# A change to a kernel

A Trainium2 kernel in raw Bass. Each change is traced through the code before it is run; then its result is given, and at the end why.

## The inputs

From the reference program:

~~~python
kernel_name = 'mk_adaln_d4_jaxref_r8_fcd7f0'
~~~

The reference program's inputs, by name, type and shape:

~~~text
L0_attn_hidden_states: float32 [2, 1024, 128]
L0_attn_W_in: float32 [512, 128]
L0_attn_conv_w: float32 [256, 1, 4]
L0_attn_conv_b: float32 [256]
L0_attn_W_x: float32 [40, 256]
L0_attn_W_dt: float32 [256, 8]
L0_attn_b_dt: float32 [256]
L0_attn_W_out: float32 [128, 256]
L0_attn_A_log: float32 [256, 16]
L0_attn_D: float32 [256]
L0_ffn_w_gate: float32 [352, 128]
L0_ffn_w_up: float32 [352, 128]
L0_ffn_w_down: float32 [128, 352]
L0_c: float32 [2, 128]
L0_wmod: float32 [128, 768]
L1_attn_W_q: float32 [128, 128]
L1_attn_b_q: float32 [128]
L1_attn_W_k: float32 [128, 128]
L1_attn_b_k: float32 [128]
L1_attn_W_v: float32 [128, 128]
L1_attn_b_v: float32 [128]
L1_attn_W_o: float32 [128, 128]
L1_attn_b_o: float32 [128]
L1_ffn_weight: float32 [128, 128]
L1_ffn_aux_weight1: float32 [128, 128]
L1_ffn_aux_weight2: float32 [128, 128]
L1_ffn_bias: float32 [128]
L1_c: float32 [2, 128]
L1_wmod: float32 [128, 768]
L2_attn_w_qkv: float32 [128, 384]
L2_attn_w_out: float32 [128, 128]
L2_ffn_gate_w: float32 [8, 128]
L2_ffn_wi_gate: float32 [8, 512, 128]
L2_ffn_wi_up: float32 [8, 512, 128]
L2_ffn_wo: float32 [8, 128, 512]
L2_c: float32 [2, 128]
L2_wmod: float32 [128, 768]
L3_attn_Wq: float32 [128, 128]
L3_attn_Wk: float32 [128, 128]
L3_attn_Wv: float32 [128, 128]
L3_attn_Wo: float32 [128, 128]
L3_attn_lambda_q1: float32 [8]
L3_attn_lambda_k1: float32 [8]
L3_attn_lambda_q2: float32 [8]
L3_attn_lambda_k2: float32 [8]
L3_attn_ln_w: float32 [16]
L3_attn_ln_b: float32 [16]
L3_ffn_gate_w: float32 [128, 8]
L3_ffn_w1: float32 [8, 128, 512]
L3_ffn_w2: float32 [8, 512, 128]
L3_c: float32 [2, 128]
L3_wmod: float32 [128, 768]
~~~

## The kernel

This version passes the check below. Parts that the changes do not touch are left out, as marked.

~~~python
from contextlib import ExitStack
import numpy as np
import concourse.bass as bass
from concourse import mybir
ALU = mybir.AluOpType
ACT = mybir.ActivationFunctionType
F32 = mybir.dt.float32
BF16 = mybir.dt.bfloat16
U32 = mybir.dt.uint32
I32 = mybir.dt.int32
AX_X = mybir.AxisListType.X
P = 128
D = 128
B, S = 2, 1024
NTOK = B * S
NT = NTOK // P
TPB = S // P
CH = 512
NCH = NTOK // CH
TPC = CH // P
CPB = S // CH
NL = 4
LN_EPS = 1e-5
DI, DS, DTR, KC = 256, 16, 8, 4
ET = DI // P
FI, FB = 352, 16
# ... lines 27 to 30 left out
NH, DH = 16, 8
# ... lines 32 to 35 left out
LAMBDA_INIT = 0.8 - 0.6 * float(np.exp(-0.3 * 12))
L3_SCORE = float(D3) ** -0.25
L3_EPS = 1e-8
# ... lines 39 to 46 stand in the diff
class Tally:
    def __init__(self, sem):
        self.sem, self.n = sem, 0
    def up(self):
        self.n += 1
        return self.sem, 1
    def now(self):
        return self.sem, self.n
# ... lines 55 to 57 left out
def _program(nc, A, out, top):
    def sem(name):
        return top.enter_context(nc.semaphore(name))
    def sb(name, shape, dt=F32, ctx=top):
        return ctx.enter_context(nc.sbuf_tensor("sb_" + name, shape, dt))
    pe, dv, ac, gp, sp = nc.tensor, nc.vector, nc.scalar, nc.gpsimd, nc.sync
    ps = top.enter_context(nc.psum_tensor("ps", [P, 8, CH], F32))
    x = sb("x", [P, NT, D])
    hT = sb("hT", [P, NTOK])
    xn = sb("xn", [P, NT, D])
    ident = sb("ident", [P, P])
# ... lines 69 to 71 left out
    silc = sb("silc", [P, NL, B])
    stats = sb("stats", [P, NT, 6])
    meanvar = sb("meanvar", [P, NT, 2])
# ... lines 75 to 81 stand in the diff
    l1_rows3 = sb("l1_rows3", [96, 4 * D], BF16)
    l1_sel3 = sb("l1_sel3", [96, P], BF16)
    f0_ctx = ExitStack()
# ... lines 85 to 92 left out
    ld = {}
    def load(grp, pairs):
        if grp not in ld:
            ld[grp] = (sem("ld_" + grp), 16 * len(pairs))
        for dst, src in pairs:
            sp.dma_start(dst, src).then_inc(ld[grp][0], 16)
    def load_weights(grp, names):
        load(grp, [(w[n][:], A[n]) for n in names])
    v_step, a_step, g_step = Tally(sem("v_step")), Tally(sem("a_step")), Tally(sem("g_step"))
# ... lines 102 to 115 left out
    def x_ready(e, stage):
        e.wait_ge(ln_stat, NCH * (stage + 1))
    def deviations(stage, c):
        ts = slice(c * TPC, (c + 1) * TPC)
        gp.wait_ge(ln_stat, NCH * stage + c + 1)
        gp.tensor_scalar(rstd[:, ts], meanvar[:, ts, 1], LN_EPS, None, ALU.add).then_inc(*g_step.up())
        gp.wait_ge(*g_step.now())
        gp.tensor_tensor(rstd[:, ts], rstd[:, ts], half[:, ts], ALU.pow).then_inc(ln_rstd, 1)
    def normalise(stage, c):
        dv.wait_ge(ln_rstd, NCH * stage + c + 1)
# ... lines 126 to 129 left out
    def close_chunk(stage, c):
        dv.wait_ge(x_new, NCH * stage + c + 1)
# ... lines 132 to 136 left out
    def normalised(e, stage, c):
        e.wait_ge(ln_xn, NCH * stage + c + 1)
# ... lines 139 to 155 left out
    def fp4(src, dst, rows, nb, tmp, small):
# ... lines 157 to 159 left out
        blk = lambda a: a.rearrange("p (k i) -> p k i", i=FB)
        wide = lambda a: a.unsqueeze(2).to_broadcast([rows, nb, FB])
        dv.tensor_reduce(sc, blk(src), AX_X, ALU.max, apply_absolute_value=True).then_inc(*v_step.up())
# ... lines 163 to 173 left out
        dv.tensor_tensor(blk(v), blk(src), wide(rs), ALU.mult).then_inc(*v_step.up())
        yield
        dv.wait_ge(*v_step.now())
        dv.tensor_scalar(e.bitcast(U32), v.bitcast(U32), 0x7F800000, None, ALU.bitwise_and).then_inc(*v_step.up())
# ... lines 178 to 187 left out
        dv.tensor_tensor(v, v, e, ALU.subtract).then_inc(*v_step.up())
# ... lines 189 to 201 left out
    def sync_start():
        load("x", [(x[:], A["x"])])
        load("ident", [(ident[:], A["ident"])])
        for grp in ("mod", "f0", "l0"):
            load_weights(grp, [n for n in w if n.split("_")[1] == grp])
        load_weights("rest", [n for grp in ("l1", "l2", "f2", "l3") for n in w if n.split("_")[1] == grp])
        sp.dma_start(A["moe_y"].rearrange("(b p) r -> p b r", p=P),
                     A["c_f2_zero"].unsqueeze(1).to_broadcast([P, 2 * NT, D])).then_inc(moe_filled, 16)
    def scalar_start():
        ac.wait_ge(*ld["mod"])
        ac.activation(silc[:], w["c_mod_c"][:], ACT.Silu).then_inc(*a_step.up())
        ac.wait_ge(mod_mm, MOD_F)
        ac.activation(modF[:].rearrange("p l j b -> p (l j b)"), ps[:, 4, 0:NL * 4 * B], ACT.Copy).then_inc(mod_act, 1)
# ... lines 215 to 218 left out
        ac.activation(mod0[:, 0].rearrange("p b d -> p (b d)"), ps[:, 5, 0:B * D], ACT.Copy).then_inc(mod_act, 1)
# ... lines 220 to 223 left out
        ac.activation(twice, g_ps, ACT.Abs, scale=2.0).then_inc(mod_act, 1)
# ... lines 225 to 251 left out
    def tensor_gates():
        pe.wait_ge(mod_act, ACT_MOD0)
        rows = [(l, b, part) for l in range(NL) for part in (2, 5) for b in range(B)]
# ... lines 255 to 282 left out
    def layer0_mixer(ctx):
# ... lines 284 to 412 left out
        def tensor_scan():
# ... lines 414 to 423 left out
            def c_row(k, i):
                b, n = divmod(k, DS)
                row, hf = (DS + n, i) if i < CPB else (n, CPB - 1)
# ... lines 427 to 741 left out
    def gpsimd_layer1_constants():
        rows, wo = w["w_l1_rows"], w["w_l1_o"]
# ... lines 744 to 752 left out
        for r0 in (0, 32, 64):
            gp.memset(l1_sel3[r0:r0 + 1, :], 1.0)
        for r0, rest in ((32, 1), (64, 2)):
# ... lines 756 to 765 left out
    def layer0_ffn(ctx):
        G = TPC
        EARLY = (B - 1) * CPB
        NG = NT // G
        tmp = sb("f0_tmp", [P, 2, G * FI], ctx=ctx)
# ... lines 771 to 779 left out
        x_tr, xq, gu, silu, hid = sem("f0_xtr"), sem("f0_xq"), sem("f0_gu"), sem("f0_silu"), sem("f0_hid")
# ... lines 781 to 851 left out
        def tensor():
# ... lines 853 to 896 left out
            def keep_busy(at):
                pe.wait_ge(*at)
                for _ in range(3):
                    pe.matmul(ps[:, 0, 0:FI], ident[:], wguT[:, 0, :], start=True, stop=True)
# ... lines 901 to 963 left out
    def layer1_mixer(ctx):
        wq, wkv, wf, bq = w["w_l1_q"], w["w_l1_kv"], w["w_l1_ffn"], w["w_l1_bq"]
        decc, decr, blk = w["c_l1_decc"], w["c_l1_decr"], w["c_l1_blk"]
# ... lines 967 to 1199 left out
    def load_late(stage, groups):
        x_ready(sp, stage)
        for grp, names in groups:
            for name in names:
                w[name] = sb("s" + name, list(A[name].shape), A[name].dtype, ctx=last_ctx)
            load_weights(grp, names)
# ... lines 1206 to 1238 left out
    def layer2_mixer(ctx):
# ... lines 1240 to 1242 left out
        R = 9 * DH
        HG = 4
# ... lines 1245 to 1278 left out
        turns = [([(k - 1 - i, i) for i in (2, 1, 0) if 0 <= k - 1 - i < len(units)], k if k < len(units) else None)
# ... lines 1280 to 1282 left out
        for splits, _ in turns:
# ... lines 1284 to 1294 left out
        def order():
# ... lines 1296 to 1330 left out
            at_max, at_out, s_max, s_out = 0.0, 0.0, 0, 0
            gen_max, gen_out = maxima(0), None
            while s_out < NSET:
                if s_max < NSET and at_max < (at_out if gen_out else s_out) + LEAD:
                    step, at = next(gen_max)
# ... lines 1336 to 1344 left out
                step, at = next(gen_out)
# ... lines 1346 to 1358 left out
        for step in steps:
# ... lines 1360 to 1371 left out
        def tensor():
# ... lines 1373 to 1391 left out
            def maxima(n, s, group):
# ... lines 1393 to 1413 left out
                elif group[0] == "all":
                    _, t, _, key = group
                    for h in range(HG):
                        m = score(h // 2, h % 2 * 256, 256, h, t, key, True, True)
                else:
                    _, t, _, key, width, pair = group
# ... lines 1420 to 1423 left out
            for step in steps:
# ... lines 1425 to 1433 left out
                elif kind == "score":
                    _, _, qc, kt, h, q0, width = step
# ... lines 1436 to 1442 left out
                elif kind == "pv":
                    _, _, qc, kt, width = step
# ... lines 1445 to 1486 left out
        def scalar():
# ... lines 1488 to 1502 left out
            for step in steps:
                kind = step[0]
                if kind == "score":
                    _, s, qc, kt, h, q0, width = step
# ... lines 1507 to 1527 left out
        def vector():
# ... lines 1529 to 1546 left out
            def reduce_group(n, s, group):
                z, b0 = s % 2, n % 2 * 2
                blocks = ps[:, b0:b0 + 2, :].rearrange("p k (h n) -> p k h n", h=HG)
                if group[0] == "diagonals":
                    _, ta, tb = group
                    dst, src = mxp[:, z, 0, :, ta:tb + 1:tb - ta].rearrange("p h t -> p t h"), blocks
                elif group[0] in ("first", "tail"):
                    step = 1 if group[0] == "first" else 2
                    dst, src = mxp[:, z, 0:step + 1:step, :, group[1]], blocks
                elif group[0] == "all":
                    _, t, part_, _ = group
                    dst = mxp[:, z, part_, :, t]
                    src = ps[:, b0:b0 + 2, :].rearrange("p k (h n) -> p (k h) n", h=2)
                else:
                    _, t, part_, _, width, pair = group
# ... lines 1562 to 1615 left out
        def gpsimd():
# ... lines 1617 to 1643 left out
            for step in steps:
# ... lines 1645 to 1649 left out
                elif step[0] == "score" and step[4] == HG - 1:
                    _, _, qc, kt, _, _, _ = step
# ... lines 1652 to 1664 left out
        def sync():
# ... lines 1666 to 1671 left out
            def stack(s):
# ... lines 1673 to 1680 left out
                for a in range(3):
                    rows = slice(a * 3 * DH, (a + 1) * 3 * DH)
                    src = spill[0, h0:h0 + HG].rearrange("g d r n -> (d r) g n")[:, :, b * S:(b + 1) * S]
                    sp.dma_start(qs[i][rows], src).then_inc(stacked[i], 16)
                    for d in range(3):
                        rows = slice((a * 3 + d) * DH, (a * 3 + d + 1) * DH)
# ... lines 1687 to 1709 left out
    def layer3_mixer(ctx):
# ... lines 1711 to 1819 left out
        def vector():
# ... lines 1821 to 1830 left out
            def softmax(b):
# ... lines 1832 to 1836 left out
                wide = stf.unsqueeze(2).to_broadcast([P, TPB * 2 * H3, H3])
# ... lines 1838 to 1840 left out
                dv.tensor_reduce(stf, scf, AX_X, ALU.max).then_inc(soft, 1)
                dv.wait_ge(soft, n + 1)
                dv.tensor_tensor(scf, scf, wide, ALU.subtract).then_inc(soft, 1)
                dv.wait_ge(exped, EXP0 + b + 2)
                dv.tensor_reduce(stf, scf, AX_X, ALU.add).then_inc(soft, 1)
# ... lines 1846 to 1851 left out
                dv.tensor_tensor(scf, scf, wide, ALU.mult).then_inc(soft, 1)
# ... lines 1853 to 1855 left out
            def summed(dst, src, n):
                dv.wait_ge(prod_v, n)
                dv.tensor_reduce(dst, src, AX_X, ALU.add).then_inc(sum_v, 1)
# ... lines 1859 to 1902 left out
            for b in range(B):
# ... lines 1904 to 1909 left out
                dv.tensor_reduce(ss, xf(b), AX_X, ALU.add).then_inc(*v_step.up())
# ... lines 1911 to 1913 left out
            for b in range(B):
# ... lines 1915 to 1918 left out
                dv.tensor_tensor(af(b), af(b), ss.unsqueeze(2).to_broadcast([P, n, E3]), ALU.mult).then_inc(*v_step.up())
                dv.wait_ge(*v_step.now())
                dv.wait_ge(lam_v, LAM)
                dv.tensor_tensor(af(b), af(b), lb[:, 0, :].unsqueeze(1).to_broadcast([P, n, E3]), ALU.mult).then_inc(*v_step.up())
                dv.wait_ge(*v_step.now())
                dv.tensor_tensor(xf(b), af(b), lb[:, 1, :].unsqueeze(1).to_broadcast([P, n, E3]), ALU.add).then_inc(mixed, 1)
            project_vector(1, 6)
        def gpsimd():
            def pool_sums(src, dst):
                gp.tensor_tensor(src[:, :, 0:4], src[:, :, 0:4], src[:, :, 4:8], ALU.add).then_inc(*g_step.up())
                gp.wait_ge(*g_step.now())
                gp.tensor_tensor(src[:, :, 0:2], src[:, :, 0:2], src[:, :, 2:4], ALU.add).then_inc(*g_step.up())
                gp.wait_ge(*g_step.now())
                gp.tensor_tensor(dst, src[:, :, 0], src[:, :, 1], ALU.add).then_inc(sum_g, 1)
            gp.wait_ge(*ld["rest"])
# ... lines 1934 to 1964 left out
    rt_mm, rt_exp, rt_w, rt_ohb = sem("rt_mm"), sem("rt_exp"), sem("rt_w"), sem("rt_ohb")
    rt_owner, rt_at, rt_lo, rt_hi, rt_hot, rt_tables = (sem("rt_owner"), sem("rt_at"), sem("rt_lo"), sem("rt_hi"),
# ... lines 1967 to 1973 stand in the diff
    y_scaled, y_pair, y_gated = sem("moe_yscaled"), sem("moe_ypair"), sem("moe_ygated")
    MM_RANK, MM_TABLE = NCH + 1, NCH + 2
    def experts(ctx, l, gw, w_in, w_up, w_out, func, capacity, loads):
        nth = l - 2
        stage = 2 * l + 1
        mod_nth = 5 + 3 * nth
        gated_up = w_up is not None
# ... lines 1981 to 1990 stand in the diff
        td = sb(tag + "td", [P, NT], ctx=ctx)
        oh = sb(tag + "oh", [P, 2, NE, NT], BF16, ctx=ctx)
        run = sb(tag + "run", [P, 2, NE, NT], BF16, ctx=ctx)
        keep = sb(tag + "keep", [P, 2, NE, NT], ctx=ctx)
# ... lines 1995 to 2019 stand in the diff
        r0 = (NCH + 2) * nth
        lgp = lambda t: ps[:, 4 + t // TPC, t % TPC * NE:(t % TPC + 1) * NE]
# ... lines 2022 to 2028 stand in the diff
            for c in range(NCH):
                dv.wait_ge(rt_mm, r0 + c + 1)
# ... lines 2031 to 2038 left out
            for k in range(2):
                dv.tensor_tensor(oh[:, k].rearrange("p e t -> p t e"), iota[:].unsqueeze(1).to_broadcast([P, NT, NE]),
                                 idx[:, :, k].unsqueeze(2).to_broadcast([P, NT, NE]), ALU.is_equal).then_inc(rt_ohb, 1)
# ... lines 2042 to 2045 left out
            dv.tensor_tensor(td[:], top8[:, :, 1], top8[:, :, 0], ALU.subtract).then_inc(*v_step.up())
            td_at.append(v_step.now())
        def vector_weights():
            dv.wait_ge(rt_exp, nth + 1)
            dv.tensor_scalar(tw[:, :, 0], td[:], 1.0, None, ALU.add).then_inc(*v_step.up())
            dv.wait_ge(*v_step.now())
            dv.reciprocal(tw[:, :, 0], tw[:, :, 0]).then_inc(*v_step.up())
            dv.wait_ge(*v_step.now())
            dv.tensor_tensor(tw[:, :, 1], tw[:, :, 0], td[:], ALU.mult).then_inc(rt_w, 1)
        def vector_slots():
            rank = ps[:, 4, 0:n2].rearrange("p (k e t) -> p k e t", k=2, e=NE)
            total = ps[:, 5, 0:2 * NE].rearrange("p (k e) -> p k e", k=2)
            dv.wait_ge(rt_mm, r0 + MM_RANK)
            if capacity:
                dv.tensor_scalar(cnt[:, 0:2, :], total, float(capacity), None, ALU.min).then_inc(*v_step.up())
            else:
# ... lines 2062 to 2084 stand in the diff
            dv.tensor_tensor(pos[:], rank, base[:].unsqueeze(3).to_broadcast([P, 2, NE, NT]), ALU.add).then_inc(*v_step.up())
            dv.wait_ge(*v_step.now())
# ... lines 2087 to 2103 stand in the diff
            dv.wait_ge(*v_step.now())
            dv.tensor_scalar(sblk[:], slot[:], 1.0 / P, -1.0 / P - 0.5 + 0.5 / P, ALU.mult, ALU.add).then_inc(*v_step.up())
            dv.wait_ge(*v_step.now())
            dv.tensor_scalar(sblk[:], sblk[:], ROUND, None, ALU.add).then_inc(*v_step.up())
            dv.wait_ge(*v_step.now())
            dv.tensor_scalar(sblkb[:], sblk[:], ROUND, None, ALU.subtract).then_inc(*v_step.up())
# ... lines 2110 to 2117 stand in the diff
                for hf in range(2):
                    t0 = hf * HT
# ... lines 2120 to 2130 stand in the diff
            dv.tensor_scalar(tmp[:], hi, float(NT) + 0.5, float(-NT), ALU.is_gt, ALU.mult).then_inc(*v_step.up())
            at_tmp = v_step.now()
            dv.tensor_scalar(row[:], hi, 0.0, float(NOWHERE), ALU.is_equal, ALU.mult).then_inc(*v_step.up())
            at_row = v_step.now()
            dv.wait_ge(*at_lo)
            dv.tensor_scalar(tok[:], lo, -1.0, 0.0, ALU.add, ALU.max).then_inc(*v_step.up())
            dv.wait_ge(*at_tmp)
            dv.wait_ge(*v_step.now())
            dv.tensor_tensor(tok_i[:], tok[:], tmp[:], ALU.add).then_inc(rt_tables, 1)
            dv.wait_ge(*at_row)
# ... lines 2141 to 2152 stand in the diff
            def turned(c):
                normalised(pe, stage, c)
                for t in range(TPC):
                    i = pe.transpose(ps[:, c, t * P:(t + 1) * P], xn[:, c * TPC + t, :], ident[:])
                i.then_inc(ln_tr, 1)
            pe.wait_ge(*ld["rest"])
            def routed(c):
                features(pe, mod_nth, c)
                for t in range(c * TPC, (c + 1) * TPC):
                    i = pe.matmul(lgp(t), hT[:, t * P:(t + 1) * P], gw[:], start=True, stop=True)
                i.then_inc(rt_mm, 1)
            def back_to_rows(c):
                for t in range(TPC):
                    i = pe.transpose(ps[:, c, t * P:(t + 1) * P], hT[:, c * CH + t * P:c * CH + (t + 1) * P], ident[:])
# ... lines 2167 to 2180 left out
            pe.matmul(ps[:, 5, 0:2 * NE], w["c_f2_ones"][:], run[:, :, :, NT - 1].rearrange("p k e -> p (k e)"),
                      start=True, stop=True).then_inc(rt_mm, 1)
            for c in range(1, NCH):
                back_to_rows(c)
            for k in range(2):
                pe.wait_ge(rt_lo, 2 * nth + k + 1)
                pe.wait_ge(rt_hi, 2 * nth + k + 1)
# ... lines 2188 to 2200 stand in the diff
                if c == NCH - 2:
                    rows_evacuated(0)
            for c in range(1, NCH):
                rows_evacuated(c)
            ac.wait_ge(*td_at[0])
            ac.activation(td[:], td[:], ACT.Exp).then_inc(rt_exp, 1)
            ac.wait_ge(*ld["f2c"])
            for k in range(2):
                ac.wait_ge(rt_at, 2 * nth + k + 1)
                ac.activation(at_blk[:, k, :, 0, :], in_blk[:, k], ACT.Copy, scale=w["c_f2_ids"][:, 2 * NT:2 * NT + 1]).then_inc(rt_lo, 1)
        def sync_rows():
# ... lines 2212 to 2315 stand in the diff
                            .rearrange("(p t) d -> p t d", t=NT)[:, t0:t1, :]).then_inc(y_back[c], 16)
        def scalar_sums():
            for c in range(NCH):
                ac.wait_ge(rt_w, nth + 1)
                ac.wait_ge(y_back[c], 32 * (nth + 1))
                for t in range(c * TPC, (c + 1) * TPC):
                    i = ac.activation(rows[:, 0, t, :], rows[:, 0, t, :], ACT.Copy, scale=tw[:, t, 0:1])
                i.then_inc(y_scaled, 1)
        def gpsimd_sums():
            for c in range(NCH + 1):
                if c < NCH:
                    b = c * CH // S
                    y0 = rows[:, 0, c * TPC:(c + 1) * TPC, :]
                    gp.wait_ge(y_pair, NCH * nth + c + 1)
                    gp.tensor_tensor(y0, y0, gate[:, l, 1, b, :].unsqueeze(1).to_broadcast([P, TPC, D]), ALU.mult).then_inc(y_gated, 1)
                if l + 1 < NL and c > 0:
                    gp.wait_ge(y_gated, NCH * nth + min(c + 1, NCH))
                    deviations(stage + 1, c - 1)
        def vector_sums():
            def pair(c):
                dv.wait_ge(y_scaled, NCH * nth + c + 1)
                for t in range(c * TPC, (c + 1) * TPC):
                    i = dv.scalar_tensor_tensor(rows[:, 0, t, :], rows[:, 1, t, :], tw[:, t, 1:2], rows[:, 0, t, :], ALU.mult, ALU.add)
                i.then_inc(y_pair, 1)
            pair(0)
            for c in range(NCH):
                ts = slice(c * TPC, (c + 1) * TPC)
                if c + 1 < NCH:
                    pair(c + 1)
                dv.wait_ge(y_gated, NCH * nth + c + 1)
# ... lines 2346 to 2353 stand in the diff
        gpsimd_tables()
        tensor_routing()
        scalar_routing()
# ... lines 2357 to 2380 stand in the diff
        layer3_mixer(ctx)
    with ExitStack() as ctx:
        experts(ctx, 3, w["w_l3_gw"], w["w_f3_in"], None, w["w_f3_out"], ACT.Gelu, None, ("f3",))
# ... lines 2384 to 2388 left out
    for grp in ld:
        sp.wait_ge(*ld[grp])
    sp.wait_ge(stored, 16 * NCH)
    last_ctx.close()
def laid_out(inp):
# ... lines 2394 to 2436 left out
    freq = (f(1.0) / f(10000.0) ** (np.arange(0, DH, 2, dtype=f) / f(DH))).astype(f)
    ang = (np.arange(S, dtype=f)[:, None] * freq[None, :]).astype(f)
# ... lines 2439 to 2441 left out
    later = np.triu(np.ones((P, P)), 1) * NEG
# ... lines 2443 to 2445 left out
    out["w_f2_in"] = np.ascontiguousarray(inp["L2_ffn_wi_gate"].transpose(2, 0, 1))
    out["w_f2_up"] = np.ascontiguousarray(inp["L2_ffn_wi_up"].transpose(2, 0, 1))
# ... lines 2448 to 2454 stand in the diff
    W = {n: inp["L3_attn_" + n] for n in ("Wq", "Wk", "Wv")}
    pair = np.arange(D).reshape(-1, 2)[:, ::-1].reshape(-1)
# ... lines 2457 to 2461 left out
    freq = (f(1.0) / f(10000.0) ** (np.arange(0, D3, 2, dtype=f) / f(D3))).astype(f)
    ang = np.repeat((np.arange(S, dtype=f)[:, None] * freq[None, :]).astype(f), 2, 1)
    sign = np.tile(np.array([-1.0, 1.0], f), D3 // 2)
    tab = np.stack([np.cos(ang), np.sin(ang) * sign], 1).astype(f)
    out["c_l3_rope"] = np.ascontiguousarray(tab.reshape(TPB, P, 2, D3).transpose(1, 0, 2, 3))
# ... lines 2467 to 2485 left out
~~~

## The check

Each version is built for the chip and then run in the instruction-level simulator with its race detector on. The run must end, and the outputs must be finite and agree with the reference within bounds. A version can fail by a data race, a semaphore race, a deadlock, NaN or inf, wrong values, a read of memory that it has not written, or a refusal by the build. The simulator fills memory that was never written with NaN and refuses most reads of bytes that still belong to an earlier tile. The race detector takes semaphore waits and drains, with what follows from them, as order. Queue order serves between TensorE's matmuls and transposes, except in the row-tile case below; on another engine it does not order a compute instruction's write after an earlier compute instruction's read, whatever the distance. It also counts as data races, when nothing orders them, two engines on one PSUM bank and 32-partition quadrant, reads included; two matmuls from different row tiles of one tiling mode into one bank and quadrant; and two Pool instructions in which different Q7 cores both read or both write the same 16 partitions, the cores being counted from each operand's start partition. A wait on an engine's compute instruction covers its earlier compute instructions. Most reads of SBUF or PSUM bytes last written under another tensor's name are refused, padding included.

## Change 1, to the kernel above

~~~diff
--- before.py
+++ after.py
@@ -39,8 +39,9 @@
 NE, FE = 8, 512
 FT = FE // P
 CAPACITY = 320
-NBLK = (2 * NTOK + NE * (P - 1)) // P
-NBUF, QBUF = 3, 6
+NSLOT = 2 * NTOK // P
+NPASS = NSLOT + NE - 1
+NBUF, QBUF, XBUF = 3, 6, 16
 LEAD = 1.3
 NOWHERE = 1 << 20
 ROUND = 1.5 * 2.0 ** 23
@@ -75,7 +76,7 @@
     half = sb("half", [P, NT])
     rstd = sb("rstd", [P, NT])
     w = {}
-    late = ("w_f2_in", "w_f2_up", "w_f2_out", "c_f2_zero", "c_f2_iota", "c_f2_ids", "c_f2_block")
+    late = ("w_f2_in", "w_f2_up", "w_f2_out", "c_f2_zero", "c_f2_iota", "c_f2_ids", "c_f2_pass")
     for name in A:
         if name[:2] in ("w_", "c_") and name.split("_")[1] not in ("mod", "f3") and name not in late:
             w[name] = sb("s" + name, list(A[name].shape), A[name].dtype)
@@ -1967,7 +1968,7 @@
                                                         sem("rt_hot"), sem("rt_tables"))
     rows_tr, rows_out, h_put = sem("moe_rtr"), sem("moe_rout"), sem("moe_put")
     s_in = [sem(f"moe_in{j}") for j in range(QBUF)]
-    s_out = [sem(f"moe_out{j}") for j in range(NBUF)]
+    s_out = sem("moe_out")
     s_tr, s_x, s_up, s_act, s_gated = sem("moe_tr"), sem("moe_x"), sem("moe_up"), sem("moe_act"), sem("moe_gated")
     s_wu, s_wd, s_dn, s_y = sem("moe_wu"), sem("moe_wd"), sem("moe_dn"), sem("moe_y")
     y_back = [sem(f"moe_back{c}") for c in range(NCH)]
@@ -1981,10 +1982,10 @@
         h_rows, ysum = A["moe_h"], A["moe_y"]
         tag = f"f{l}_"
         rows = sb(tag + "rows", [P, 2, NT, D], ctx=ctx)
+        y_all = rows[:].rearrange("p k t d -> p (k t) d")
+        xr = hT[:].rearrange("p (z n) -> p z n", z=XBUF)
         in_q = sb(tag + "inq", [P, QBUF, D], ctx=ctx)
-        xT = sb(tag + "xT", [P, NBUF, P], ctx=ctx)
         hid = sb(tag + "hid", [P, NBUF, FE], ctx=ctx)
-        yb = sb(tag + "yb", [P, NBUF, D], ctx=ctx)
         top8 = sb(tag + "top", [P, NT, NE], ctx=ctx)
         idx = sb(tag + "idx", [P, NT, NE], U32, ctx=ctx)
         tw = sb(tag + "tw", [P, NT, 2], ctx=ctx)
@@ -1995,25 +1996,34 @@
         kept = sb(tag + "kept", [P, 2, NE, NT], ctx=ctx)
         pos = sb(tag + "pos", [P, 2, NE, NT], ctx=ctx)
         cnt = sb(tag + "cnt", [P, 3, NE], ctx=ctx)
-        blk = sb(tag + "blk", [P, 4, NE], ctx=ctx)
+        ones = sb(tag + "ones", [P, NE], ctx=ctx)
+        cum = sb(tag + "cum", [P, NE], ctx=ctx)
+        edge = sb(tag + "edge", [P, 2, NE], ctx=ctx)
+        ends = sb(tag + "ends", [P, NE], ctx=ctx)
+        jump = sb(tag + "jump", [P, 3, NE - 1], ctx=ctx)
         base = sb(tag + "base", [P, 2, NE], ctx=ctx)
-        cmp_ = sb(tag + "cmp", [1, NBLK, NE], ctx=ctx)
-        ofb = sb(tag + "ofb", [1, NBLK], ctx=ctx)
+        past_end = sb(tag + "pend", [P, NPASS, NE - 1], ctx=ctx)
+        jumps = sb(tag + "jumps", [P, 2, NPASS, NE - 1], ctx=ctx)
+        ofp = sb(tag + "ofp", [P, 4, NPASS], ctx=ctx)
+        block_f = sb(tag + "blockf", [P, NPASS], ctx=ctx)
+        mask = sb(tag + "mask", [P, 2, NPASS], ctx=ctx)
         slot = sb(tag + "slotf", [P, 2, NT], ctx=ctx)
-        owner = sb(tag + "owner", [1, NBLK], I32, ctx=ctx)
+        owner = sb(tag + "owner", [1, NPASS], I32, ctx=ctx)
+        x_at = sb(tag + "xat", [1, NPASS], I32, ctx=ctx)
+        y_at = sb(tag + "yat", [1, NPASS], I32, ctx=ctx)
         sblk = sb(tag + "sblk", [P, 2, NT], ctx=ctx)
         sblkb = sb(tag + "sblkb", [P, 2, NT], BF16, ctx=ctx)
         off = sb(tag + "soff", [P, 2, NT], BF16, ctx=ctx)
-        in_blk = sb(tag + "inblk", [P, 2, NT, NBLK], BF16, ctx=ctx)
-        at_blk = sb(tag + "atblk", [P, 2, NT, 2, NBLK], BF16, ctx=ctx)
+        in_blk = sb(tag + "inblk", [P, 2, NT, NSLOT], BF16, ctx=ctx)
+        at_blk = sb(tag + "atblk", [P, 2, NT, 2, NSLOT], BF16, ctx=ctx)
         shared = sb(tag + "shared", [P, 4 * FE], ctx=ctx)
         own = shared[:].rearrange("p (z n f) -> p z n f", z=2, n=2)
-        ids = sb(tag + "idsf", [P, 2, NBLK], ctx=ctx)
-        row = sb(tag + "row", [P, NBLK], ctx=ctx)
-        tok = sb(tag + "tok", [P, NBLK], ctx=ctx)
-        tmp = sb(tag + "tmp", [P, NBLK], ctx=ctx)
-        row_i = sb(tag + "rowi", [P, NBLK], I32, ctx=ctx)
-        tok_i = sb(tag + "toki", [P, NBLK], I32, ctx=ctx)
+        ids = sb(tag + "idsf", [P, 2, NSLOT], ctx=ctx)
+        row = sb(tag + "row", [P, NSLOT], ctx=ctx)
+        tok = sb(tag + "tok", [P, NSLOT], ctx=ctx)
+        tmp = sb(tag + "tmp", [P, NSLOT], ctx=ctx)
+        row_i = sb(tag + "rowi", [P, NSLOT], I32, ctx=ctx)
+        tok_i = sb(tag + "toki", [P, NSLOT], I32, ctx=ctx)
         at_off = shared[:].bitcast(BF16).rearrange("p (k t n) -> p k t n", k=2, t=NT)
         n2 = 2 * NT * NE
         HT = NT // 2
@@ -2022,7 +2032,7 @@
         def vector_router():
             iota = w["c_l0_iota"]
             dv.memset(keep[:], 1.0).then_inc(*v_step.up())
-            dv.memset(blk[:, 3, :], 1.0).then_inc(*v_step.up())
+            dv.memset(ones[:], 1.0).then_inc(*v_step.up())
             dv.wait_ge(*v_step.now())
             dv.memset(keep[:, :, :, 0:1], 0.0).then_inc(*v_step.up())
             at_keep = v_step.now()
@@ -2062,23 +2072,13 @@
                 dv.tensor_copy(cnt[:, 0:2, :], total).then_inc(*v_step.up())
             dv.wait_ge(*v_step.now())
             dv.tensor_tensor(cnt[:, 2, :], cnt[:, 0, :], cnt[:, 1, :], ALU.add).then_inc(*v_step.up())
-            dv.wait_ge(*v_step.now())
-            dv.tensor_scalar(blk[:, 0, :], cnt[:, 2, :], 1.0 / P, (P - 1) / P - 0.5 + 0.5 / P,
-                             ALU.mult, ALU.add).then_inc(*v_step.up())
-            at_blocks = v_step.now()
+            at_count = v_step.now()
             if capacity:
                 dv.scalar_tensor_tensor(kept[:], rank, float(capacity), oh[:], ALU.is_le, ALU.mult).then_inc(*v_step.up())
-            dv.wait_ge(*at_blocks)
-            dv.tensor_scalar(blk[:, 0, :], blk[:, 0, :], ROUND, None, ALU.add).then_inc(*v_step.up())
-            dv.wait_ge(*v_step.now())
-            dv.tensor_scalar(blk[:, 0, :], blk[:, 0, :], ROUND, None, ALU.subtract).then_inc(*v_step.up())
-            dv.wait_ge(*v_step.now())
-            dv.tensor_tensor_scan(blk[:, 2, :], blk[:, 3, :], blk[:, 0, :], 0.0, ALU.mult, ALU.add).then_inc(*v_step.up())
-            at_last.append(v_step.now())
-            dv.wait_ge(*v_step.now())
-            dv.tensor_tensor(blk[:, 1, :], blk[:, 2, :], blk[:, 0, :], ALU.subtract).then_inc(*v_step.up())
-            dv.wait_ge(*v_step.now())
-            dv.tensor_scalar(base[:, 0, :], blk[:, 1, :], float(P), float(P), ALU.mult, ALU.add).then_inc(*v_step.up())
+            dv.wait_ge(*at_count)
+            dv.tensor_tensor_scan(cum[:], ones[:], cnt[:, 2, :], 0.0, ALU.mult, ALU.add).then_inc(*v_step.up())
+            dv.wait_ge(*v_step.now())
+            dv.scalar_tensor_tensor(base[:, 0, :], cum[:], float(P), cnt[:, 2, :], ALU.add, ALU.subtract).then_inc(*v_step.up())
             dv.wait_ge(*v_step.now())
             dv.tensor_tensor(base[:, 1, :], base[:, 0, :], cnt[:, 0, :], ALU.add).then_inc(*v_step.up())
             dv.wait_ge(*v_step.now())
@@ -2087,17 +2087,61 @@
             dv.tensor_tensor(pos[:], pos[:], (kept if capacity else oh)[:], ALU.mult).then_inc(*v_step.up())
             dv.wait_ge(*v_step.now())
             dv.tensor_reduce(slot[:], pos[:].rearrange("p k e t -> p k t e"), AX_X, ALU.add).then_inc(*v_step.up())
-        def vector_owner():
-            wide_e = blk[0:1, 2, :].unsqueeze(1).to_broadcast([1, NBLK, NE])
-            wide_b = w["c_f2_block"][:].unsqueeze(2).to_broadcast([1, NBLK, NE])
-            dv.wait_ge(*at_last[0])
-            dv.tensor_tensor(cmp_[:], wide_e, wide_b, ALU.is_le).then_inc(*v_step.up())
-            dv.wait_ge(*v_step.now())
-            dv.tensor_reduce(ofb[:], cmp_[:], AX_X, ALU.add).then_inc(*v_step.up())
-            dv.wait_ge(*v_step.now())
-            dv.tensor_scalar(ofb[:], ofb[:], float(NE - 1), None, ALU.min).then_inc(*v_step.up())
-            dv.wait_ge(*v_step.now())
-            dv.tensor_copy(owner[:], ofb[:]).then_inc(rt_owner, 1)
+        def vector_passes():
+            wide = [P, NPASS, NE - 1]
+            dv.tensor_scalar(edge[:, 0, :], base[:, 0, :], 1.0 / P, -1.5 + 0.5 / P, ALU.mult, ALU.add)
+            dv.tensor_scalar(edge[:, 1, :], cum[:], 1.0 / P, (P - 1) / P - 0.5 + 0.5 / P,
+                             ALU.mult, ALU.add).then_inc(*v_step.up())
+            dv.wait_ge(*v_step.now())
+            dv.tensor_scalar(edge[:], edge[:], ROUND, None, ALU.add).then_inc(*v_step.up())
+            dv.wait_ge(*v_step.now())
+            dv.tensor_scalar(edge[:], edge[:], ROUND, None, ALU.subtract).then_inc(*v_step.up())
+            dv.wait_ge(*v_step.now())
+            dv.tensor_tensor(ends[:], edge[:, 1, :], edge[:, 0, :], ALU.subtract).then_inc(*v_step.up())
+            dv.tensor_tensor(jump[:, 0, :], edge[:, 1, 0:NE - 1], edge[:, 0, 1:], ALU.subtract).then_inc(*v_step.up())
+            dv.wait_ge(*v_step.now())
+            dv.tensor_tensor_scan(ends[:], ones[:], ends[:], 0.0, ALU.mult, ALU.add).then_inc(*v_step.up())
+            dv.wait_ge(*v_step.now())
+            dv.tensor_tensor(past_end[:], ends[:, 0:NE - 1].unsqueeze(1).to_broadcast(wide),
+                             w["c_f2_pass"][:].unsqueeze(2).to_broadcast(wide), ALU.is_le).then_inc(*v_step.up())
+            at_past = v_step.now()
+            dv.wait_ge(*at_past)
+            dv.tensor_reduce(ofp[:, 0], past_end[:], AX_X, ALU.add).then_inc(*v_step.up())
+            at_owner = v_step.now()
+            dv.tensor_tensor(jumps[:, 0], past_end[:], jump[:, 0:1, :].to_broadcast(wide), ALU.mult).then_inc(*v_step.up())
+            at_jumps = v_step.now()
+            dv.wait_ge(*at_owner)
+            dv.tensor_copy(owner[:], ofp[0:1, 0]).then_inc(rt_owner, 1)
+            dv.wait_ge(*at_jumps)
+            dv.tensor_reduce(ofp[:, 1], jumps[:, 0], AX_X, ALU.add).then_inc(*v_step.up())
+            dv.wait_ge(*v_step.now())
+            dv.tensor_tensor(block_f[:], w["c_f2_pass"][:], ofp[:, 1], ALU.subtract).then_inc(*v_step.up())
+            at_block.append(v_step.now())
+        def vector_places():
+            dv.wait_ge(*at_block[0])
+            dv.tensor_copy(x_at[:], block_f[0:1]).then_inc(*v_step.up())
+            dv.tensor_scalar(y_at[:], block_f[0:1], float(NSLOT - 1), None, ALU.min).then_inc(*v_step.up())
+            dv.wait_ge(*v_step.now())
+            dv.tensor_scalar(x_at[:].bitcast(U32), x_at[:].bitcast(U32), XBUF - 1, None,
+                             ALU.bitwise_and).then_inc(rt_owner, 1)
+        def vector_masks():
+            wide = [P, 2, NPASS, NE - 1]
+            dv.tensor_copy(jump[:, 1, :], cnt[:, 2, 0:NE - 1]).then_inc(*v_step.up())
+            dv.tensor_copy(jump[:, 2, :], cnt[:, 2, 1:]).then_inc(*v_step.up())
+            dv.tensor_scalar(block_f[:], block_f[:], float(P), w["c_f2_ids"][:, 2 * NT:2 * NT + 1],
+                             ALU.mult, ALU.add).then_inc(*v_step.up())
+            dv.wait_ge(*v_step.now())
+            dv.tensor_tensor(jumps[:], past_end[:].unsqueeze(1).to_broadcast(wide),
+                             jump[:, 1:3, :].unsqueeze(2).to_broadcast(wide), ALU.mult).then_inc(*v_step.up())
+            dv.wait_ge(*v_step.now())
+            dv.tensor_reduce(ofp[:, 2:4], jumps[:], AX_X, ALU.add).then_inc(*v_step.up())
+            dv.wait_ge(*v_step.now())
+            dv.tensor_tensor(mask[:, 0], block_f[:], ofp[:, 2], ALU.is_ge).then_inc(*v_step.up())
+            dv.scalar_tensor_tensor(mask[:, 1], block_f[:], cnt[:, 2, 0:1], ofp[:, 3],
+                                    ALU.subtract, ALU.is_lt).then_inc(*v_step.up())
+            dv.wait_ge(*v_step.now())
+            dv.tensor_tensor(mask[:, 0], mask[:, 0], mask[:, 1], ALU.mult).then_inc(*v_step.up())
+            at_mask.append(v_step.now())
         def vector_tables():
             iota = w["c_f2_iota"]
             dv.wait_ge(*ld["f2c"])
@@ -2110,8 +2154,8 @@
             dv.tensor_scalar(sblk[:], sblk[:], ROUND, None, ALU.subtract).then_inc(*v_step.up())
             dv.wait_ge(*v_step.now())
             for k in range(2):
-                dv.tensor_tensor(in_blk[:, k], iota[:, 0:NBLK].unsqueeze(1).to_broadcast([P, NT, NBLK]),
-                                 sblkb[:, k].unsqueeze(2).to_broadcast([P, NT, NBLK]), ALU.is_equal).then_inc(rt_at, 1)
+                dv.tensor_tensor(in_blk[:, k], iota[:, 0:NSLOT].unsqueeze(1).to_broadcast([P, NT, NSLOT]),
+                                 sblkb[:, k].unsqueeze(2).to_broadcast([P, NT, NSLOT]), ALU.is_equal).then_inc(rt_at, 1)
             dv.scalar_tensor_tensor(off[:], sblk[:], -float(P), slot[:], ALU.mult, ALU.add).then_inc(*v_step.up())
             dv.wait_ge(*v_step.now())
             for k in range(2):
@@ -2120,11 +2164,10 @@
                     dv.tensor_tensor(at_off[:, k, t0:t0 + HT, :], iota[:].unsqueeze(1).to_broadcast([P, HT, P]),
                                      off[:, k, t0:t0 + HT].unsqueeze(2).to_broadcast([P, HT, P]),
                                      ALU.is_equal).then_inc(rt_hot, 1)
-            vector_owner()
-            vector_weights()
+            vector_passes()
             lo, hi = ids[:, 0], ids[:, 1]
             dv.wait_ge(rt_mm, r0 + MM_TABLE)
-            dv.tensor_copy(ids[:].rearrange("p a b -> p (a b)"), ps[:, 5, 0:2 * NBLK]).then_inc(*v_step.up())
+            dv.tensor_copy(ids[:].rearrange("p a b -> p (a b)"), ps[:, 5, 0:2 * NSLOT]).then_inc(*v_step.up())
             dv.wait_ge(*v_step.now())
             dv.scalar_tensor_tensor(lo, lo, float(NT), hi, ALU.mult, ALU.add).then_inc(*v_step.up())
             at_lo = v_step.now()
@@ -2141,12 +2184,13 @@
             dv.scalar_tensor_tensor(row[:], tmp[:], float(-(NTOK - NT) // NT), row[:], ALU.mult, ALU.add).then_inc(*v_step.up())
             dv.wait_ge(*v_step.now())
             dv.scalar_tensor_tensor(row_i[:], lo, -1.0, row[:], ALU.add, ALU.add).then_inc(rt_tables, 1)
+            vector_places()
         def gpsimd_tables():
             gp.wait_ge(*ld["f2c"])
             for k in range(2):
                 gp.wait_ge(rt_at, 2 * nth + k + 1)
                 gp.tensor_tensor(at_blk[:, k, :, 1, :], in_blk[:, k],
-                                 w["c_f2_ids"][:, k * NT:(k + 1) * NT].unsqueeze(2).to_broadcast([P, NT, NBLK]),
+                                 w["c_f2_ids"][:, k * NT:(k + 1) * NT].unsqueeze(2).to_broadcast([P, NT, NSLOT]),
                                  ALU.mult).then_inc(rt_hi, 1)
                 gp.wait_ge(rt_hi, 2 * nth + k + 1)
         def tensor_routing():
@@ -2188,13 +2232,13 @@
                 for hf in range(2):
                     pe.wait_ge(rt_hot, 4 * nth + 2 * k + hf + 1)
                     for t in range(hf * HT, (hf + 1) * HT):
-                        i = pe.matmul(ps[:, 5, 0:2 * NBLK], at_off[:, k, t, :], at_blk[:, k, t].rearrange("p a b -> p (a b)"),
+                        i = pe.matmul(ps[:, 5, 0:2 * NSLOT], at_off[:, k, t, :], at_blk[:, k, t].rearrange("p a b -> p (a b)"),
                                       start=k + t == 0, stop=k == 1 and t == NT - 1)
             i.then_inc(rt_mm, 1)
         def scalar_routing():
             def rows_evacuated(c):
                 ac.wait_ge(rows_tr, NCH * nth + c + 1)
-                ac.activation(rows[:, 0, c * TPC:(c + 1) * TPC, :], ps[:, c, :].rearrange("p (t d) -> p t d", d=D),
+                ac.activation(rows[:, 1, c * TPC:(c + 1) * TPC, :], ps[:, c, :].rearrange("p (t d) -> p t d", d=D),
                               ACT.Copy).then_inc(rows_out, 1)
             for c in range(NCH):
                 modulate_chunk(l, 1, mod_nth, c)
@@ -2212,104 +2256,127 @@
             for c in range(NCH):
                 sp.wait_ge(rows_out, NCH * nth + c + 1)
                 sp.dma_start(h_rows.rearrange("(p t) d -> p t d", t=NT)[:, c * TPC:(c + 1) * TPC, :],
-                             rows[:, 0, c * TPC:(c + 1) * TPC, :]).then_inc(h_put, 16)
-        def past(e, sem_, k, back=0):
-            if k - back >= 0:
-                e.wait_ge(sem_, nth * NBLK + k - back + 1)
-        def past_dma(e, sems, k, back=0):
-            if k - back >= 0:
-                n = len(sems)
-                j = (k - back) % n
-                before = nth * len(range(j, NBLK, n))
-                e.wait_ge(sems[j], (before + (k - back) // n + 1) * 16)
-        def blocks(step, most):
-            for s in range(-most, NBLK):
-                step(s)
-        def inside(k):
-            return 0 <= k < NBLK
-        def expert_of(e, k):
-            return e.value_load(owner[0:1, k:k + 1], min_val=0, max_val=NE - 1)
-        def tensor_block(s):
-            k = s + 2
-            if inside(k):
-                past_dma(pe, s_in, k)
-                past(pe, s_x, k, 1)
-                pe.transpose(ps[:, 6, 0:P], in_q[:, k % QBUF, 0:D], ident[:]).then_inc(s_tr, 1)
-            k = s + 1
-            if inside(k):
-                past(pe, s_x, k)
-                past(pe, s_gated, k, 2)
+                             rows[:, 1, c * TPC:(c + 1) * TPC, :]).then_inc(h_put, 16)
+        def past_block(e, sem_, k):
+            if k >= 0:
+                e.wait_ge(sem_, nth * NSLOT + k + 1)
+        def past_pass(e, sem_, k):
+            if k >= 0:
+                e.wait_ge(sem_, nth * NPASS + k + 1)
+        def gathered(e, k):
+            j = k % QBUF
+            before = nth * len(range(j, NSLOT, QBUF))
+            e.wait_ge(s_in[j], (before + k // QBUF + 1) * 16)
+        def inside(i):
+            return 0 <= i < NPASS
+        turn_step = [k - 2 - min(5, max(k - 2, 0) // 4) for k in range(NSLOT)]
+        turns = lambda s: [k for k in range(NSLOT) if turn_step[k] == s]
+        TURN_BANK = (6, 5)
+        def at_index(e, table, i, n):
+            return e.value_load(table[0:1, i:i + 1], min_val=0, max_val=n - 1)
+        def keep_busy():
+            for _ in range(3):
+                pe.matmul(ps[:, 4, :], ident[:], hT[:, 0:CH], start=True, stop=True)
+        def tensor_step(s):
+            for k in turns(s):
+                gathered(pe, k)
+                past_block(pe, s_x, k - 2)
+                pe.transpose(ps[:, TURN_BANK[k % 2], 0:P], in_q[:, k % QBUF, 0:D], ident[:]).then_inc(s_tr, 1)
+            i = s + 1
+            if inside(i):
+                r = at_index(pe, x_at, i, XBUF)
+                past_block(pe, s_x, min(i, NSLOT - 1))
+                past_pass(pe, s_gated, i - 2)
                 for n in range(2 if gated_up else 1):
-                    past(pe, s_wu if gated_up and n == 0 else s_wd, k)
+                    past_pass(pe, s_wu if gated_up and n == 0 else s_wd, i)
                     for f in range(FT):
                         fs = slice(f * P, (f + 1) * P)
-                        m = pe.matmul(ps[:, 2 * (k % 2) + n, fs], own[:, k % 2, n, fs], xT[:, k % NBUF, :],
+                        m = pe.matmul(ps[:, 2 * (i % 2) + n, fs], own[:, i % 2, n, fs], xr[:, bass.ds(r, 1), :],
                                       start=True, stop=True)
                 m.then_inc(s_up, 1)
-            k = s
-            if inside(k):
-                e = expert_of(pe, k)
-                past(pe, s_gated, k)
-                past(pe, s_y, k, 1)
+            i = s
+            if inside(i):
+                e = at_index(pe, owner, i, NE)
+                past_pass(pe, s_gated, i)
+                past_pass(pe, s_y, i - 1)
                 for f in range(FT):
-                    m = pe.matmul(ps[:, 7, 0:D], hid[:, k % NBUF, f * P:(f + 1) * P],
+                    m = pe.matmul(ps[:, 7, 0:D], hid[:, i % NBUF, f * P:(f + 1) * P],
                                   w_out[:, bass.ds(e, 1), f, :], start=f == 0, stop=f == FT - 1)
                 m.then_inc(s_dn, 1)
-        def scalar_block(s):
-            def own_weights(k):
-                e = expert_of(ac, k)
-                past(ac, s_up, k, 2)
-                ac.activation(own[:, k % 2, 0, :], w_in[:, bass.ds(e, 1), :], ACT.Copy).then_inc(s_wu, 1)
-            k = s + 2
-            if inside(k):
-                if gated_up and k == 0:
-                    own_weights(0)
-                    own_weights(1)
-                past(ac, s_tr, k)
-                past(ac, s_up, k, NBUF)
-                ac.activation(xT[:, k % NBUF, :], ps[:, 6, 0:P], ACT.Copy).then_inc(s_x, 1)
-                if gated_up and k >= 2:
-                    own_weights(k)
-            k = s + 1
-            if inside(k):
-                past(ac, s_up, k)
-                past(ac, s_dn, k, NBUF)
-                ac.activation(hid[:, k % NBUF, :], ps[:, 2 * (k % 2), :], func).then_inc(s_act if gated_up else s_gated, 1)
-        def vector_block(s):
-            k = s + 2
-            if inside(k):
-                e = expert_of(dv, k)
-                past(dv, s_up, k, 2)
-                dv.tensor_copy(own[:, k % 2, int(gated_up), :],
+        def scalar_step(s):
+            def own_weights(i):
+                e = at_index(ac, owner, i, NE)
+                past_pass(ac, s_up, i - 2)
+                ac.activation(own[:, i % 2, 0, :], w_in[:, bass.ds(e, 1), :], ACT.Copy).then_inc(s_wu, 1)
+            if gated_up and s == -2:
+                own_weights(0)
+                own_weights(1)
+            for k in turns(s):
+                past_block(ac, s_tr, k)
+                past_pass(ac, s_up, k - XBUF + NE - 1)
+                ac.activation(xr[:, k % XBUF, :], ps[:, TURN_BANK[k % 2], 0:P], ACT.Copy).then_inc(s_x, 1)
+            i = s + 2
+            if gated_up and 2 <= i < NPASS:
+                own_weights(i)
+            i = s + 1
+            if inside(i):
+                past_pass(ac, s_up, i)
+                past_pass(ac, s_dn, i - NBUF)
+                ac.activation(hid[:, i % NBUF, :], ps[:, 2 * (i % 2), :], func).then_inc(s_act if gated_up else s_gated, 1)
+        def vector_step(s):
+            i = s + 2
+            if inside(i):
+                e = at_index(dv, owner, i, NE)
+                past_pass(dv, s_up, i - 2)
+                dv.tensor_copy(own[:, i % 2, int(gated_up), :],
                                (w_up if gated_up else w_in)[:, bass.ds(e, 1), :]).then_inc(s_wd, 1)
-            k = s + 1
-            if gated_up and inside(k):
-                past(dv, s_act, k)
-                dv.tensor_tensor(hid[:, k % NBUF, :], hid[:, k % NBUF, :], ps[:, 2 * (k % 2) + 1, :],
+            if s == -1:
+                vector_weights()
+                vector_masks()
+                dv.wait_ge(h_put, 16 * NCH * (nth + 1))
+                dv.wait_ge(*at_zero[0])
+                dv.wait_ge(*at_mask[0])
+            i = s + 1
+            if gated_up and inside(i):
+                past_pass(dv, s_act, i)
+                dv.tensor_tensor(hid[:, i % NBUF, :], hid[:, i % NBUF, :], ps[:, 2 * (i % 2) + 1, :],
                                  ALU.mult).then_inc(s_gated, 1)
-            k = s
-            if inside(k):
-                past(dv, s_dn, k)
-                past_dma(dv, s_out, k, NBUF)
-                dv.tensor_copy(yb[:, k % NBUF, :], ps[:, 7, 0:D]).then_inc(s_y, 1)
+            i = s
+            if inside(i):
+                if i < NT:
+                    dv.memset(y_all[:, NT + i, :], 0.0).then_inc(*v_step.up())
+                    at_zero.append(v_step.now())
+                b = at_index(dv, y_at, i, NSLOT)
+                past_pass(dv, s_dn, i)
+                past_pass(dv, s_y, i - 1)
+                dv.wait_ge(*at_zero[-1])
+                y_ = y_all[:, bass.ds(b, 1), :].rearrange("p b d -> p (b d)")
+                dv.scalar_tensor_tensor(y_, ps[:, 7, 0:D], mask[:, 0, i:i + 1], y_, ALU.mult, ALU.add).then_inc(s_y, 1)
+        def gpsimd_zeros():
+            x_ready(gp, stage)
+            gp.memset(rows[:, 0], 0.0).then_inc(*g_step.up())
+            at_zero.append(g_step.now())
         def gpsimd_blocks():
-            gp.wait_ge(rt_tables, 2 * (nth + 1))
+            gp.wait_ge(rt_tables, 2 * nth + 1)
             gp.wait_ge(moe_filled, 16)
             gp.wait_ge(h_put, 16 * NCH * (nth + 1))
-            for s in range(NBLK + QBUF - 1):
-                if s < NBLK:
-                    past(gp, s_tr, s, QBUF)
-                    gp.indirect_dma_start(in_q[:, s % QBUF, :], None, h_rows,
-                                          bass.IndirectOffsetOnAxis(ap=tok_i[:, s:s + 1], axis=0)).then_inc(s_in[s % QBUF], 16)
-                k = s - QBUF + 1
-                if k >= 0:
-                    past(gp, s_y, k)
-                    gp.indirect_dma_start(ysum, bass.IndirectOffsetOnAxis(ap=row_i[:, k:k + 1], axis=0),
-                                          yb[:, k % NBUF, :], None, bounds_check=2 * NTOK - 1, oob_is_err=False
-                                          ).then_inc(s_out[k % NBUF], 16)
+            def gather(k):
+                past_block(gp, s_tr, k - QBUF)
+                gp.indirect_dma_start(in_q[:, k % QBUF, :], None, h_rows,
+                                      bass.IndirectOffsetOnAxis(ap=tok_i[:, k:k + 1], axis=0)).then_inc(s_in[k % QBUF], 16)
+            def scatter(k):
+                past_pass(gp, s_y, k + NE - 1)
+                gp.indirect_dma_start(ysum, bass.IndirectOffsetOnAxis(ap=row_i[:, k:k + 1], axis=0),
+                                      y_all[:, k, :], None, bounds_check=2 * NTOK - 1, oob_is_err=False).then_inc(s_out, 16)
+            for k in range(NT):
+                gather(k)
+            gp.wait_ge(rt_tables, 2 * (nth + 1))
+            for k in range(NSLOT):
+                scatter(k)
+                if NT + k < NSLOT:
+                    gather(NT + k)
         def rows_back(e, k):
-            for j in range(NBUF):
-                e.wait_ge(s_out[j], (nth + 1) * NBLK // NBUF * 16)
+            e.wait_ge(s_out, (nth + 1) * NSLOT * 16)
             for c in range(NCH):
                 t0, t1 = c * TPC, (c + 1) * TPC
                 e.dma_start(rows[:, k, t0:t1, :], ysum[k * NTOK:(k + 1) * NTOK, :]
@@ -2346,8 +2413,9 @@
                 dv.tensor_tensor(x[:, ts, :], x[:, ts, :], rows[:, 0, ts, :], ALU.add).then_inc(x_new, 1)
                 if l + 1 < NL:
                     close_chunk(stage, c)
-        td_at, at_last = [], []
+        td_at, at_block, at_mask, at_zero = [], [], [], []
         x_ready(sp, stage)
+        gpsimd_zeros()
         vector_router()
         vector_slots()
         vector_tables()
@@ -2357,24 +2425,26 @@
         sync_rows()
         gpsimd_blocks()
         for grp in loads:
-            pe.wait_ge(*ld[grp])
-        for grp in loads:
-            for e in (ac, dv):
+            for e in (pe, ac, dv):
                 e.wait_ge(*ld[grp])
-        ac.wait_ge(rt_tables, 2 * (nth + 1))
-        pe.wait_ge(rt_owner, nth + 1)
+        OWNER, PLACES = 2 * nth + 1, 2 * (nth + 1)
+        ac.wait_ge(rt_owner, OWNER)
+        ac.wait_ge(rt_mm, r0 + MM_TABLE)
+        keep_busy()
+        pe.wait_ge(rt_owner, PLACES)
         pe.wait_ge(rt_tables, 2 * (nth + 1))
         pe.wait_ge(rows_out, NCH * (nth + 1))
-        dv.wait_ge(rt_tables, 2 * (nth + 1))
-        blocks(tensor_block, 2)
-        blocks(scalar_block, 2)
-        blocks(vector_block, 2)
+        dv.wait_ge(rt_owner, PLACES)
+        for s in range(-2, NPASS):
+            tensor_step(s)
+            scalar_step(s)
+            vector_step(s)
         rows_back(sp, 0)
         rows_back(ac, 1)
         scalar_sums()
         gpsimd_sums()
         vector_sums()
-    load_late(5, (("f2c", ("c_f2_iota", "c_f2_ids", "c_f2_block")), ("f2o", ("w_f2_out",)), ("f3", ("w_f3_in", "w_f3_out"))))
+    load_late(5, (("f2c", ("c_f2_iota", "c_f2_ids", "c_f2_pass")), ("f2o", ("w_f2_out",)), ("f3", ("w_f3_in", "w_f3_out"))))
     with ExitStack() as ctx:
         experts(ctx, 2, w["w_f2_gw"], w["w_f2_in"], w["w_f2_up"], w["w_f2_out"], ACT.Silu, CAPACITY, ("f2i", "f2o"))
     with ExitStack() as ctx:
@@ -2448,7 +2518,7 @@
     out["w_f2_out"] = np.ascontiguousarray(inp["L2_ffn_wo"].transpose(0, 2, 1).reshape(NE, FT, P, D).transpose(2, 0, 1, 3))
     out["c_f2_upper"] = (np.triu(np.ones((P, P))) - 1.0).astype(bf)
     out["c_f2_ones"] = np.ones((P, P)).astype(bf)
-    out["c_f2_block"] = np.arange(NBLK, dtype=f).reshape(1, -1)
+    out["c_f2_pass"] = np.tile(np.arange(NPASS, dtype=f), (P, 1))
     out["c_f2_ids"] = np.concatenate([np.tile(np.arange(1, 2 * NT + 1, dtype=f), (P, 1)), np.arange(P, dtype=f).reshape(P, 1)], 1)
     out["c_f2_iota"] = np.tile(np.arange(1, P + 1, dtype=f), (P, 1)).astype(bf)
     out["c_f2_zero"] = np.zeros((P, D), f)
~~~

### Trace

1. The hunks, in order.
   - Constants: NSLOT = 4096/128 = 32, NPASS = 39, XBUF = 16.
   - `c_f2_block` becomes `c_f2_pass`, [P, 39].
   - `s_out` becomes one semaphore.
   - Buffers: `xT` and `yb` go. `xr` is a view of `hT` in 16 slots, and `y_all` is a view of `rows` in 32 blocks. Pass tables are added.
   - `vector_router` and `vector_slots`: experts are packed without padding.
   - `vector_owner` becomes `vector_passes`, `vector_places` and `vector_masks`.
   - Slot tables have width 32, and rows are evacuated to `rows[:, 1]`.
   - Engine steps run by pass, with transposes in banks 6 and 5, `keep_busy` in bank 4, y accumulation in SBUF, and zero fills.
   - Gathers and scatters are split, and the start waits are rearranged.

2. Slot arithmetic. `base[:, 0]` is cum + 128 - cnt, so start + 128. Rank 1 at start 0 gives slot 129, sblk 1 and off 1. That matches `iota`, which begins at 1. A dropped token has slot 0, and its sblk rounds to -1, which matches nothing. The largest slot is 128 + 4096, so sblk is 32 and the width of 32 suffices.

3. Pass arithmetic. `edge[:, 0]` is start/128 - 0.5 + 1/256 rounded: 0 gives 0, 127 gives 0, 128 gives 1, a floor. `edge[:, 1]` is cum/128 + 0.496 rounded: 0 gives 0, 1 gives 1, 128 gives 1, a ceiling. Each jump is 0 or 1, so the passes total at most 32 + 7 = 39. Owner is a sum of seven comparisons, at most 7. Trailing passes have blocks up to 38; `y_at` clamps to 31 and `x_at` masks to 0..15, both within the `value_load` bounds.

4. Masks. `ofp[:, 2]` sums the counts of passed experts, which is the start; `block_f - cnt0 < ofp[:, 3]` means position < end. Trailing positions reach or exceed the last end, so the mask is 0, and the PSUM product is of finite stale `xr` data. Nothing but zero is added.

5. Same-engine order on VectorE. The first `edge` write has no increment, but the next one does and the wait on it covers both. Is `block_f` overwritten in `vector_masks` while `vector_places` still reads it? Both readers increment v_step and `dv.wait_ge(*v_step.now())` follows before the bitwise op. `jumps[:]` is rewritten after the wait on the reduce that read `jumps[:, 0]`. `kept` increments before the later waits that precede its use. These hold.

6. Owner and place tables. `rt_owner` gets 1 from the owner copy and 1 from the bitwise op, so 2 per layer. ScalarE reads only `owner` after 2*nth+1; TensorE and VectorE wait 2*(nth+1), which covers `x_at` and `y_at`. `c_f2_pass` is in group f2c, and `vector_tables` waits on it before `vector_passes`.

7. `shared` holds at_off (2*16*128*2 = 8192 B) and `own`. ScalarE no longer waits for rt_tables before `own_weights(0)`. Could it overwrite at_off under the table matmuls? `ac.wait_ge(rt_mm, r0 + MM_TABLE)` waits for the last of them. VectorE waited for the same count for `ids`.

8. PSUM. `keep_busy` writes bank 4, whose rank VectorE reads for `pos`; TensorE has already waited rt_hot, incremented after that read. Bank 5 was read by the `ids` copy, covered by rt_tables. Transpose k waits s_x of k-2, the same bank's last reader. Up pass i waits s_gated i-2, down pass i waits s_y i-1. Banks 0 to 3 are covered by rows_out.

9. `xr` over `hT`. The routing matmuls and `keep_busy` read hT earlier on the TensorE queue; ScalarE's write waits s_tr, an increment on a later TensorE instruction. PE completes in program order, as the Trainium skill's TensorE page states. Slot k%16 held block k-16, whose last pass is at most k-9; the code waits `s_up` at k - 16 + 7. For k = 16 that is pass 7. A trailing block 32 reads slot 0 (block 16), with s_x already waited to 31.

10. Turn schedule. Steps are k=0:-2, 1:-1, 2:0, 5:3, 6:3, 16:11, 22:15, 31:24. Block i is turned by step i-2 at the latest, before up pass i at step i-1. At step 3, transpose 6 waits s_x of 4, which ScalarE makes in step 2. ScalarE's step -2 fills own 0 and 1 and then x0; TensorE's step -1 needs x0, s_wu 0 and s_wd 0, all available.

11. Does the Pool queue close a cycle? Gathers 0..15 come first; gather 15 waits s_tr 9, which needs no scatter. Scatter k waits s_y of pass k+7; TensorE steps up to k+7 need turns only to block k+14, gathered already by gather(16+k') with k' <= k-2. Gather 16+k then waits s_tr k+10, again already gathered. For k = 0, s_y 7 needs blocks up to 11. At the end scatter 31 waits pass 38, the last. No cycle.

12. `rows` as y. The Pool memset of `rows[:, 0]` follows x_ready, and VectorE waits `at_zero[0]`. `rows[:, 1]` is read by the h_put DMAs; VectorE waits 16*NCH*(nth+1) at step -1, before the first memset of block 16 at step 0. Block 16+i is zeroed in step i and first touched by pass 16+i or later. Each accumulation waits the memset and s_y i-1. Block k's last pass is at most k+7, clamped block 31 included (38), so the scatter read is ordered. The memset's order after the earlier holders of those bytes rests on x_ready; the mixer tails are left out.

13. Semaphore counts. s_in j has 6 uses for j = 0 and 1, else 5; `len(range(j, 32, 6))` agrees. Gather k+6 waits s_tr k, which followed the full count. `s_out` is waited only at all 32*16 = 512 per layer, a complete total, so the DMA page's warning about partial counts on a shared semaphore does not bite.

14. Legality. `y_` is written with one PSUM input, one SBUF input and a [P,1] mask; at most one PSUM tensor input is the rule. Pool touches only SBUF. The broadcasts have at most four dimensions, like `pos`. `keep_busy` streams 512 fp32 columns, one bank. Space: xT, yb, cmp_ and wider tables go, about 6 KB; about 5 KB comes in.

15. Weighing. The riskiest new access is the register-addressed accumulation into `y_all` beside scatters and memsets, closed by `past_pass(gp, s_y, k + NE - 1)` and `dv.wait_ge(*at_zero[-1])`. Next is the early Pool memset over reused bytes, closed by x_ready. No fault was found, so the forecast is that it passes.

Verdict before the run: it passes the check (chance of passing: 81 in 100).

### Result

The version passed the check. It also gave the right result on a Trainium2 chip.

## Why change 1 passed

A near version failed with a data race:

~~~text
RaceCondition: Single-core race (core 0)
WRITE(sb_f2_shared) without proper synchronization with prior op READ(sb_f2_shared) which is PE instruction #2361, but this WRITE is only synchronized with PE instructions through #2360.
Prior Instruction I-10653 :  PE Matmult wait:S[rt_hot]>=1 out=[dt.float32@ps_set+2560:[[4096, 128], [1, 64]]] in=[dt.bfloat16@sb_f2_atblk_set:[[2048, 128], [1, 64]], dt.bfloat16@sb_f2_shared_set:[[4096, 128], [1, 128]]] start_tensor_calc=True stop_tensor_calc=False tile_size=(128, 128) tile_position=(0, 0) 
[cut]
~~~

From that version to this one:

~~~diff
--- before.py
+++ after.py
@@ -2275,4 +2275,7 @@
         def at_index(e, table, i, n):
             return e.value_load(table[0:1, i:i + 1], min_val=0, max_val=n - 1)
+        def keep_busy():
+            for _ in range(3):
+                pe.matmul(ps[:, 4, :], ident[:], hT[:, 0:CH], start=True, stop=True)
         def tensor_step(s):
             for k in turns(s):
@@ -2427,4 +2430,6 @@
         OWNER, PLACES = 2 * nth + 1, 2 * (nth + 1)
         ac.wait_ge(rt_owner, OWNER)
+        ac.wait_ge(rt_mm, r0 + MM_TABLE)
+        keep_busy()
         pe.wait_ge(rt_owner, PLACES)
         pe.wait_ge(rt_tables, 2 * (nth + 1))
~~~

The easiest place to break is `shared`, which holds both `at_off` (8192 B of bf16 one-hots, read by the table matmuls) and `own` (expert weights, also 8192 B). The passing kernel held ScalarE back with `ac.wait_ge(rt_tables, 2 * (nth + 1))`, which VectorE reaches only after waiting for `rt_mm` at `r0 + MM_TABLE`. The change removes that wait so that weights can be copied earlier. `rt_owner` at `OWNER` covers VectorE's owner table and says nothing about the matmuls.

The near version lacks `ac.wait_ge(rt_mm, r0 + MM_TABLE)`. Its message names a write to `sb_f2_shared` ordered only through PE #2360, against the read by PE #2361, the table matmul with `start_tensor_calc=True` and `wait:S[rt_hot]>=1`. The writer is not named. It is likely ScalarE's `own_weights(0)`: that read takes the first 256 B of each partition, `own[:, 0, 0, :]` covers bytes 0 to 2047, and VectorE's first copy starts at byte 2048, after its own `rt_mm` wait.

The added wait meets the increment on the last table matmul. The deciding rule is the check's: a write needs a wait that covers an earlier read on another engine. `keep_busy()` differs too, but neither reads nor writes `shared`.

The trace in hindsight. The forecast was right. Step 7 decided it: it named the overlay of `at_off` and `own`, the lost `rt_tables` wait on ScalarE, and the `rt_mm` wait that replaces it, and it saw that VectorE already waits for the same count through `ids`. The recount agrees on 39 passes, turn steps 3, 11, 15 and 24, `s_out` at 512, and 6144 B removed against 4924 B added. Step 12 rested partly on left-out mixer tails; the pass settles that doubt for the simulator's check. The accumulation into `y_all` that step 15 ranks riskiest is properly closed, though the near run shows that the overlay was the thinner margin.

To carry over. When an engine's start wait is moved to an earlier semaphore, check each buffer it then overwrites under a shared allocation for readers on other engines that only the old wait covered; here, the table matmuls still reading `at_off` when ScalarE fills `own`.
